# A change to a kernel

A Trainium2 kernel in raw Bass. Each change is traced through the code before it is run; then its result is given, and at the end why.

## The inputs

From the reference program:

~~~python
kernel_name = 'mk_flamingo_gated_d1_seqx_r4_3ae2ac'
~~~

The reference program's inputs, by name, type and shape:

~~~text
x: float32 [8, 512, 256]
ctx_1024: float32 [8, 512, 256]
g_xattn: float32 [1]
g_ffn: float32 [1]
L0_xattn_Wq: float32 [256, 256]
L0_xattn_bq: float32 [256]
L0_xattn_Wk: float32 [256, 256]
L0_xattn_bk: float32 [256]
L0_xattn_Wv: float32 [256, 256]
L0_xattn_bv: float32 [256]
L0_xattn_Wo: float32 [256, 256]
L0_xattn_bo: float32 [256]
L0_ffn_clip_x: float32 [1]
L0_ffn_clip_down: float32 [1]
L0_ffn_w_gate: float32 [704, 256]
L0_ffn_w_up: float32 [704, 256]
L0_ffn_w_down: float32 [256, 704]
~~~

## The kernel

This version passes the check below. Parts that the changes do not touch are left out, as marked.

~~~python
from contextlib import ExitStack
import concourse.bass as bass
from concourse import mybir
F32 = mybir.dt.float32
BF16 = mybir.dt.bfloat16
I16 = mybir.dt.int16
ALU = mybir.AluOpType
ACT = mybir.ActivationFunctionType
AX = mybir.AxisListType
RMAX = bass.bass_isa.ReduceOp.max
P = 128
B, S, D, H = 8, 512, 256, 16
DK = D // H
NC = S // P
DC = D // P
CT = B * P
BANK = 512
# ... lines 18 to 40 left out
def copy_rows(sp, k_stack, q_stack, what, k_copied, q_copied, heads=slice(0, H)):
# ... lines 42 to 45 left out
def bcast_rows(vec, n):
    return vec.rearrange("(a n) -> a n", a=1).to_broadcast([P, n])
# ... lines 48 to 55 left out
class Chain:
    def __init__(self, eng, sem):
        self.eng, self.sem, self.n = eng, sem, 0
    def __call__(self, ins):
        self.n += 1
        ins.then_inc(self.sem, 1)
        self.eng.wait_ge(self.sem, self.n)
KRING = 4
PARTS = 3
NT = NC * B
# ... lines 66 to 71 stand in the diff
    if even is not None:
        sp.dma_start(even[0:HALF], rows(k_stack, 2 * p)).then_inc(loaded, 16)
    if both is not None:
        for j in range(2):
            sp.dma_start(both[j * HALF:(j + 1) * HALF], rows(q_stack, 2 * p + j)).then_inc(loaded, 16)
    if odd is not None:
        sp.dma_start(odd[HALF:P], rows(k_stack, 2 * p + 1)).then_inc(loaded, 16)
def prepare(nc, sem, x, ctx_in, wq, bq, wk, bk, wv, bv, wg, wu, wd, k_stack, q_stack, keep):
    wT, wd_T, w_scale, wd_row = keep["wT"], keep["wd_T"], keep["w_scale"], keep["wd_row"]
    stacked, vpad, xb, cb, drow, drq = (keep[n] for n in ("stacked", "vpad", "xb", "cb", "drow", "drq"))
# ... lines 82 to 84 left out
    with ExitStack() as es:
        def sb(name, shape, dt=F32):
            return es.enter_context(nc.sbuf_tensor(name, shape, dt))
# ... lines 88 to 93 left out
        wq_s = sb("wq_s", [P, DC, D])
        wk_s = sb("wk_s", [P, DC, D])
        wv_s = sb("wv_s", [P, DC, D])
        bv_s = sb("bv_s", [P, D])
        rest = sb("rest", [P, UB, BANK])
        parts = sb("parts", [P, GB, 3, CT], BF16)
        wrow = sb("wrow", [P, 2 * IC, D])
        wrq = sb("wrq", [P, 2 * IC, D], BF16)
        wq_p = sb("wq_p", [P, DC, D])
        wk_p = sb("wk_p", [P, DC, D])
# ... lines 104 to 114 left out
        psT = es.enter_context(nc.psum_tensor("psT", [P, 2, BANK], F32))
        psP = es.enter_context(nc.psum_tensor("psP", [P, PSLOTS, BANK], F32))
        psV = es.enter_context(nc.psum_tensor("psV", [P, 2, BANK], F32))
        s = {n: sem(n) for n in (
            "wk_loaded", "wq_loaded", "b_loaded", "v_w_loaded", "ffn_w_loaded", "v_projected", "v_stored", "id_f", "id_b", "ones_set", "var_ready", "root_ready",
# ... lines 120 to 122 left out
        x_loaded = [sem(f"x_loaded{i}") for i in range(2)]
        c_loaded = [sem(f"c_loaded{i}") for i in range(2)]
# ... lines 125 to 157 left out
        with nc.Block() as block:
            @block.sync
            def _(sp):
                def load_ctx(c):
                    sp.dma_start(cb[:, c % 2], c_v[c]).then_inc(c_loaded[c % 2], 16)
                def load_x(c):
                    sp.dma_start(xb[:, c % 2], x_v[c]).then_inc(x_loaded[c % 2], 16)
# ... lines 165 to 173 left out
                sp.dma_start(bv_s[:], bcast_rows(bv, D)).then_inc(s["v_w_loaded"], 16)
                load_ctx(1)
                load_x(1)
                for i, w in enumerate((wg, wu)):
# ... lines 178 to 183 left out
                for c in range(NC):
# ... lines 185 to 188 left out
                    for g in range(GROUPS):
# ... lines 190 to 200 left out
                        h0 = dc * (H // DC)
                        for r in written:
                            sp.dma_start(stack[c, h0:h0 + H // DC, r * DK:(r + 1) * DK, :].rearrange("h d x -> d h x"),
# ... lines 204 to 207 left out
            def _(pool):
                pool.memset(ones[:], 1.0).then_inc(s["ones_set"], 1)
# ... lines 210 to 212 left out
                pool.memset(keep["zero_w"][:], 0.0).then_inc(s["zeros_set"], 1)
                for u in range(NC * UN):
                    g, n = u // 2, u % 2
                    col = slice(n * BANK, (n + 1) * BANK)
                    pool.wait_ge(s["part2_ready"], u + 1)
                    nc.gpsimd.tensor_tensor(parts[:, g % GB, 2, col], rest[:, u % UB, :], parts[:, g % GB, 1, col],
# ... lines 219 to 223 left out
                pool.memset(vpad.rearrange("p c b (r e d) -> p (c b r) e d", e=3, d=DK)[:, :, 1, :], 0.0
                            ).then_inc(s["v_zeroed"], 1)
            @block.tensor
            def _(pe):
# ... lines 228 to 248 left out
                def project(c, i):
# ... lines 250 to 259 left out
                    for kc in range(DC):
                        last = nc.tensor.matmul(psP[:, u % PSLOTS, :], w_p[:, kc, dc * P:(dc + 1) * P],
                                                aT[:, kc, n * BANK:(n + 1) * BANK],
                                                start=kc == 0, stop=kc == DC - 1)
                    last.then_inc(s["projected"], 1)
                def project_v(v):
                    c, b2 = v // (B // 2), v % (B // 2)
# ... lines 267 to 270 left out
                    for j in range(2):
                        b = 2 * b2 + j
                        for kc in range(DC):
                            last = nc.tensor.matmul(psV[:, v % 2, j * D:(j + 1) * D],
                                                    cT[:, c % 2, kc, b * P:(b + 1) * P], wv_s[:, kc, :],
                                                    start=kc == 0, stop=kc == DC - 1)
# ... lines 277 to 297 left out
                pe.wait_ge(s["ones_set"], 1)
# ... lines 299 to 316 left out
                pe.wait_ge(s["ones_set"], 1)
# ... lines 318 to 322 left out
            def _(act):
# ... lines 324 to 326 left out
                def copy_ctx(k):
# ... lines 328 to 332 left out
                    nc.scalar.activation(cT[:, c % 2, w // 2, (w % 2) * BANK:(w % 2 + 1) * BANK],
                                         psT[:, k % 2, :], ACT.Copy).then_inc(s["c_copied"], 1)
                def store_weights(t):
                    act.wait_ge(s["w_turned"], t + 1)
                    if t < 2 * IC:
                        nc.scalar.activation(
                            wT[:, t // IC, :, (t % IC) * P:(t % IC + 1) * P],
                            psT[:, t % 2, :].bitcast(BF16)[:, 0:2 * P].rearrange("p (c n) -> p c n", n=P),
                            ACT.Copy).then_inc(s["w_stored"], 1)
                    else:
                        nc.scalar.activation(wd_T[:, t - 2 * IC, :], psT[:, t % 2, :].bitcast(BF16)[:, 0:D],
                                             ACT.Copy).then_inc(s["w_stored"], 1)
                def second_part(u):
                    g, n = u // 2, u % 2
                    act.wait_ge(s["rest_ready"], u + 1)
                    nc.scalar.activation(parts[:, g % GB, 1, n * BANK:(n + 1) * BANK], rest[:, u % UB, :],
                                         ACT.Copy).then_inc(s["part2_ready"], 1)
                act.wait_ge(s["ones_set"], 1)
                nc.scalar.activation(warm[:], ones[:, 0:B], ACT.Sqrt).then_inc(s["warmed"], 1)
                def permute(w_p, w_s, loaded):
                    act.wait_ge(s[loaded], 16)
                    nc.scalar.activation(w_p[:].rearrange("p c (e d h) -> p (c e) d h", e=DC, d=DK),
                                         w_s[:].rearrange("p c (e h d) -> p (c e) d h", e=DC, d=DK),
                                         ACT.Copy).then_inc(s["w_permuted"], 1)
# ... lines 357 to 361 left out
                for c in range(NC):
                    for i in range(UN):
# ... lines 364 to 370 left out
                        nc.scalar.activation(parts[:, g % GB, 0, n * BANK:(n + 1) * BANK], psP[:, u % PSLOTS, :],
# ... lines 372 to 388 left out
                nc.scalar.activation(wd_row[:], psT[:, 0, 0:D], ACT.Copy).then_inc(s["w_stored"], 1)
            @block.vector
            def _(dve):
                step = Chain(dve, s["chain"])
                def variance(c):
                    xc = xb[:, c % 2]
                    dve.wait_ge(x_loaded[c % 2], 16 * (c // 2 + 1))
# ... lines 396 to 414 left out
                def copy_x(k):
# ... lines 416 to 419 left out
                    nc.vector.tensor_copy(xT[:, c % 2, w // 2, (w % 2) * BANK:(w % 2 + 1) * BANK],
                                          psT[:, k % 2, :]).then_inc(s["x_copied"], 1)
                def store_v(v):
                    c, b2 = v // (B // 2), v % (B // 2)
# ... lines 424 to 426 left out
                    for j in range(2):
                        last = nc.vector.tensor_tensor(
                            vpad[:, c, 2 * b2 + j, :].rearrange("p (r e d) -> p r e d", e=3, d=DK)[:, :, 0:3:2, :],
                            psV[:, v % 2, j * D:(j + 1) * D].rearrange("p (r e d) -> p r e d", e=2, d=DK),
# ... lines 431 to 469 left out
                for c in range(NC):
                    for i in range(UN):
# ... lines 472 to 477 left out
                        nc.vector.scalar_tensor_tensor(
                            out=rest[:, u % UB, :], in0=psP[:, u % PSLOTS, :], scalar=(bk_s, bq_s)[m][:, dc:dc + 1],
                            in1=parts[:, g % GB, 0, n * BANK:(n + 1) * BANK], op0=ALU.add, op1=ALU.subtract
# ... lines 481 to 496 left out
def maxima(nc, sem, k_stack, q_stack, keep):
    shift, stacked = keep["shift"], keep["stacked"]
    LANES = 2
# ... lines 500 to 503 left out
    COUPLES = H // 2
    with ExitStack() as es:
        def head_tile(name):
            return es.enter_context(nc.sbuf_tensor(name, [P, NC, CT], BF16))
# ... lines 508 to 510 left out
        copies = es.enter_context(nc.sbuf_tensor("copies", [P, RING, COPIED, LANES * S], BF16))
        high = es.enter_context(nc.sbuf_tensor("high", [P, NC, LANES * S], BF16))
        ps = es.enter_context(nc.psum_tensor("ps_max", [P, NC, LANES * S], F32))
        even_loaded, odd_loaded = ([sem(f"{n}{i}") for i in range(2)] for n in ("even_loaded", "odd_loaded"))
        scored, copied, direct, updated, tiles_zeroed, folded = (
            sem(n) for n in ("max_scored", "max_copied", "max_direct", "max_updated", "tiles_zeroed", "max_folded"))
        with nc.Block() as block:
            @block.sync
            def _(sp):
                early = list(EARLY_COPIES)
                for p in range(COUPLES):
                    if p >= 2:
                        sp.wait_ge(scored, 2 * (p - 1) * UNITS)
# ... lines 524 to 531 left out
                sp.wait_ge(scored, (H - 2) * UNITS)
                for h in range(H):
# ... lines 534 to 537 left out
            def _(pe):
                for g in range(H * GROUPS):
# ... lines 540 to 550 left out
                    for kc in range(NC):
                        if g and kc == COPIED:
                            pe.wait_ge(direct, g)
                        elif g:
                            pe.wait_ge(copied, g * COPIED + (kc + 1 - COPIED))
                        for j in range(LANES):
                            b = bp * LANES + j
                            last = nc.tensor.matmul(
                                ps[:, kc, j * S:(j + 1) * S], k_head[:, kc, b * P:(b + 1) * P],
                                q_both[p % 2].rearrange("p c (b q) -> p c b q", q=P)[:, :, b, :], start=True, stop=True)
                        last.then_inc(scored, 1)
            @block.gpsimd
            def _(pool):
                zeros = (k_odd[0], slice(0, HALF)), (k_even[1], slice(HALF, P)), (k_odd[1], slice(0, HALF))
                for n, (tile, rows) in enumerate(zeros):
# ... lines 566 to 569 left out
            def _(act):
                for g in range(H * GROUPS):
                    if g > RING:
                        act.wait_ge(updated, g - RING)
                    for kc in range(COPIED):
                        act.wait_ge(scored, g * NC + (kc + 1))
                        dst = copies[:, g % RING, kc, :] if g else high[:, kc, :]
                        nc.scalar.activation(dst, ps[:, kc, :], ACT.Copy).then_inc(copied, 1)
            @block.vector
            def _(dve):
                for g in range(H * GROUPS):
                    dve.wait_ge(scored, g * NC + NC)
                    if g == 0:
                        nc.vector.tensor_copy(high[:, COPIED, :], ps[:, COPIED, :]).then_inc(direct, 1)
                        continue
                    dve.wait_ge(direct, g)
                    nc.vector.tensor_tensor(high[:, COPIED, :], ps[:, COPIED, :], high[:, COPIED, :], ALU.max
# ... lines 587 to 592 left out
                dve.wait_ge(updated, GROUPS * H - 1)
                dve.wait_ge(direct, GROUPS * H)
                nc.vector.tensor_tensor(shift[:], high[:, :, 0:S], high[:, :, S:2 * S], ALU.max).then_inc(folded, 1)
def store_sums(sp, rows_out, out_s, stored, some=range(B)):
    for b in some:
        rows = slice(32 * (b % (B // 2)), 32 * (b % (B // 2) + 1))
        sp.dma_start(rows_out[:, :, b, :].rearrange("a (r p) q -> p (a r) q", p=32),
                     out_s[rows, :].rearrange("p (r b q) -> p r b q", b=2, q=P)[:, :, b // (B // 2), :]).then_inc(stored, 16)
def attend(nc, sem, k_stack, q_stack, out_parts, ffn_small, x_first, keep):
    vpad, shift, ks, qs, out_s = keep["vpad"], keep["shift"], keep["ks"], keep["qs"], keep["out_s"]
    k_loaded, q_loaded, stored = keep["k_loaded"], keep["q_loaded"], keep["stored"]
    HB = B // 2
    STEPS = NC * H
    ALL = NC * STEPS
    PAIRS = H // 2
    CHUNK = NC * PAIRS
    ALL_PAIRS = NC * CHUNK
    LAG = 10
# ... lines 611 to 617 stand in the diff
    STORE_AT = 26
    BANK_PAIRS = BANK_HEADS // 2
    GATHER_AT = [LAG - PAIRS + BANK_PAIRS * (j + 1) for j in range(BANKS)]
    Q_STEPS = {STEPS - H + h + 2 * h // 3: h for h in range(H)}
    POOL_BLOCKS = (8, 14, 13, 13, 13, 13, 13, 13)
    END_BLOCKS = 6
    GROUPS = ((0, 1), (2, 3), (4, 5), (6,), (7,))
    def pool_share(p):
        return END_BLOCKS if p >= ALL_PAIRS - PAIRS else POOL_BLOCKS[p % PAIRS]
    def groups(r):
        for group in GROUPS:
            p = r * PAIRS + group[0]
# ... lines 630 to 636 left out
    FIRST_PRESET = 4 * LAG + 4
    def preset(n):
        return n % 4 == 0 and FIRST_PRESET <= n < 4 * ALL_PAIRS
    def shift_at(qc, kc):
        return keep["shift"][:, kc, bass.ds(qc * P, P)].rearrange("p (a q) -> p a q", a=1)
    with ExitStack() as es:
        def sb(name, shape, dt=F32):
            return es.enter_context(nc.sbuf_tensor(name, shape, dt))
        e = sb("e", [P, RING, QP, BLOCKS, 2])
        partial = sb("partial", [P, QP, len(GROUPS) + 1, 2])
# ... lines 647 to 655 stand in the diff
                                       "bo_split"))
        def e_at(p, z0, z1):
            return e[:, p % RING, :, z0:z1, :]
        def by_pairs(vec, n):
            return vec.rearrange("p (q a i) -> p q a i", a=1, i=2).to_broadcast([P, QP, n, 2])
        with nc.Block() as block:
            @block.sync
            def _(sp):
                def chunk(qc, first, last):
                    for i in range(STEPS):
# ... lines 666 to 669 left out
                        sp.wait_ge(scored, qc * (2 * STEPS) + (2 * i + 2))
                        nxt = (i + KRING) % STEPS
                        late = qc * STEPS + i
                        if first and nxt and nxt % H == 0:
                            sp.wait_ge(keep["k_copied"][nxt // H], copied_pieces(0, nxt // H))
                        sp.dma_start(ks[:, nxt % KRING, :], k_stack[nxt // H, nxt % H]
                                     ).then_inc(k_loaded[nxt % KRING], 16)
                        if late in LATE_STEPS:
                            what, half = LATE_STEPS[late]
                            copy_rows(sp, k_stack, q_stack, what, keep["k_copied"], keep["q_copied"],
                                      slice(half * PAIRS, (half + 1) * PAIRS))
# ... lines 681 to 689 left out
                def store(qc, b):
                    if b == 0:
                        sp.wait_ge(gathered, BANKS * (qc + 1))
                    store_sums(sp, out_parts[bass.ds(qc, 1)], out_s, stored, (b,))
                wo, bo, *scalars = ffn_small
                sp.dma_start(out_s[:, 0:D], bcast_rows(bo, D)).then_inc(bo_loaded, 16)
                chunk(0, True, False)
                for qc in range(1, NC - 1):
                    chunk(qc, False, False)
                chunk(NC - 1, False, True)
# ... lines 700 to 711 stand in the diff
                    kc, h = i // H, i % H
                    n = qc * (2 * STEPS) + 2 * i + half
                    bank = ps[n % SCORES]
                    if half == 0:
                        pe.wait_ge(k_loaded[i % KRING], (qc * (STEPS // KRING) + (i // KRING + 1)) * 16)
                        if kc == 0:
                            pe.wait_ge(q_loaded[h], (qc + 1) * 16)
                    if n >= SCORES:
                        pe.wait_ge(exped, n - SCORES + 1)
                    if preset(n):
                        pe.wait_ge(shift_set, (n - FIRST_PRESET) // 4 + 1)
                    else:
                        nc.tensor.matmul(bank[:], minus[:], shift_at(qc, kc).to_broadcast([P, HB, P]),
                                         start=True, stop=False, skip_group_check=True)
                    for j in range(HB):
                        b = half * HB + j
                        last = nc.tensor.matmul(bank[:, j * P:(j + 1) * P], ks[:, i % KRING, b * P:(b + 1) * P],
                                                qs[:, h, b * P:(b + 1) * P], start=False, stop=j == HB - 1,
                                                skip_group_check=True)
                    last.then_inc(scored, 1)
                def times_v(p):
                    pe.wait_ge(pool_scaled, p + 1)
                    pe.wait_ge(dve_scaled, p + 1)
# ... lines 735 to 750 stand in the diff
                    for j in range(CHUNK):
                        for half in range(4):
                            scores(qc, 2 * j + half // 2, half % 2)
                        if LAG <= j < LAG + PAIRS and (j - LAG) % BANK_PAIRS == 0:
                            bank = (j - LAG) // BANK_PAIRS
                            if not first:
                                pe.wait_ge(gathered, BANKS * (qc - 1) + bank + 1)
                            clear(bank)
                        if j >= LAG or not first:
                            times_v(qc * CHUNK + j - LAG)
# ... lines 761 to 774 stand in the diff
                        if p >= RING:
                            act.wait_ge(multiplied, p - RING + 1)
                        for half in range(4):
                            n = 4 * p + half
                            act.wait_ge(scored, n + 1)
                            nc.scalar.activation(
                                e_at(p, half * HB, (half + 1) * HB).rearrange("p q z i -> p z q i"),
                                ps[n % SCORES][:].rearrange("p (z q i) -> p z q i", z=HB, i=2),
                                ACT.Exp, scale=DK ** -0.5).then_inc(exped, 1)
                            if preset(n + SCORES - 1):
                                act.wait_ge(exped, n)
                                nc.scalar.activation(ps[(n - 1) % SCORES][:].rearrange("p (b q) -> p b q", q=P),
                                                     shift_at((p + 1) // CHUNK, (p + 1) % CHUNK // PAIRS).to_broadcast([P, HB, P]),
                                                     ACT.Copy, scale=-1.0).then_inc(shift_set, 1)
                        if j in GATHER_AT and not first:
                            if j == GATHER_AT[0]:
                                if qc >= 2:
                                    act.wait_ge(stored, 16 * B * (qc - 1))
                                else:
                                    act.wait_ge(bo_split, BO_STEPS)
# ... lines 795 to 802 left out
            def _(pool):
                def split_bias():
                    step = Chain(pool, bo_split)
                    left, parts = out_s[:, 0:D], keep["bo_parts"]
                    mid, low = slice(32, 64), slice(64, 96)
                    pool.wait_ge(bo_loaded, 16)
                    step(nc.gpsimd.tensor_copy(parts[:], left[0:96]))
                    nc.gpsimd.tensor_tensor(left[mid], left[mid], parts[mid], ALU.subtract)
                    step(nc.gpsimd.tensor_tensor(left[low], left[low], parts[low], ALU.subtract))
                    nc.gpsimd.tensor_copy(parts[mid], left[mid])
# ... lines 813 to 818 stand in the diff
                    if p % PAIRS == 0:
                        pool.wait_ge(recip_ready, r + 1)
                    share = pool_share(p)
                    part = e_at(p, 0, share)
                    nc.gpsimd.tensor_tensor(part, part, by_pairs(recip[:, r % 2, :], share), ALU.mult
                                            ).then_inc(pool_scaled, 1)
            @block.vector
            def _(dve):
                def scale(p):
                    r = p // PAIRS
                    if p % PAIRS == 0:
                        dve.wait_ge(recip_copied, r + 1)
                    share = pool_share(p)
                    part = e_at(p, share, BLOCKS)
                    nc.vector.tensor_tensor(part, part, by_pairs(recip_v[:, (r % 2) * P:(r % 2 + 1) * P], BLOCKS - share),
                                            ALU.mult).then_inc(dve_scaled, 1)
                def add_up(p, n, k):
                    dve.wait_ge(exped, 4 * (p + n))
# ... lines 837 to 839 left out
                def invert(r, n):
# ... lines 841 to 846 left out
                    if r >= 2:
                        dve.wait_ge(pool_scaled, (r - 1) * PAIRS)
                    nc.vector.reciprocal(recip[:, r % 2, :], summed[:]).then_inc(recip_ready, 1)
                    dve.wait_ge(recip_ready, r + 1)
                    nc.vector.tensor_copy(recip_v[:, (r % 2) * P:(r % 2 + 1) * P], recip[:, r % 2, :]
                                          ).then_inc(recip_copied, 1)
                for r in range(NC * NC):
                    for k, (p, n) in enumerate(groups(r)):
                        if r:
                            if k == 0:
                                dve.wait_ge(sum_done, groups_before(r) + r)
                            if p % PAIRS < PAIRS - 1:
                                for i in range(n):
                                    scale(p + i - PAIRS)
                                if p % PAIRS + n == PAIRS - 1:
                                    scale(p + n - PAIRS)
                        add_up(p, n, k)
# ... lines 864 to 872 stand in the diff
    PAIRS = B // 2
    PAIR_ITEMS = 2 * IC - 1
    ITEMS = NB // 2 * PAIR_ITEMS
    def first_item(n):
        return n // 2 * PAIR_ITEMS + (n % 2) * (IC - 1)
    def items_of(n):
# ... lines 879 to 884 left out
    with ExitStack() as es:
        def sb(name, shape, dt=F32):
            return es.enter_context(nc.sbuf_tensor(name, shape, dt))
# ... lines 888 to 891 left out
        x2 = sb("x2", [P, NT, D])
        xn = sb("xn", [P, NT, D])
        xmax = sb("xmax", [P, NB])
        amax = sb("amax", [P, 4])
        x_scale = sb("x_scale", [P, 3])
        h_scale = sb("h_scale", [P, 3])
        hmax = sb("hmax", [P, NB // 2 * PAIR_ITEMS // 2])
# ... lines 899 to 912 stand in the diff
            if n:
                pe.wait_ge(s["rounded"], DC * (n - 1) + m + 1)
# ... lines 915 to 932 stand in the diff
                @block.sync
                def _(sp):
                    for c in range(NC):
                        if c:
                            sp.dma_start(x2[:, c * B:(c + 1) * B, :], x_v[c]).then_inc(x_loaded[c], 16)
                        else:
                            store_sums(sp, out_parts[NC - 1:NC], keep["out_s"], keep["stored"])
                        if c == 1:
                            sp.wait_ge(keep["stored"], 16 * B * NC)
                            sp.dma_start(oT[:, NC - 1], out_parts[NC - 1].rearrange("(m p) b q -> p m (b q)", p=P)
# ... lines 943 to 949 stand in the diff
                        t = slice(2 * n, 2 * n + 2)
                        if n % PAIRS == 0:
                            pool.wait_ge(x_loaded[c], 16)
                        pool.wait_ge(s["y_scaled"], n + 1)
                        nc.gpsimd.tensor_tensor(x2[:, t, :], xn[:, t, :], x2[:, t, :] if c else keep["x_first"][:, t, :],
                                                ALU.add).then_inc(s["x2_ready"], 1)
                    pool.wait_ge(s["xmax_ready"], 1)
# ... lines 957 to 979 stand in the diff
                        turn(pe, 0, m)
                    pe.wait_ge(s["y_scaled"], NT // 2)
                    pe.wait_ge(s["xmax_ready"], 1)
                    spin(nc, 3, psY[:, 0, :], wT[:, 0, 0, 0:P], wT[:, 0, 0, 0:BANK])
                @block.scalar
                def _(act):
                    act.wait_ge(keep["small_loaded"], 16 * 5)
                    nc.scalar.activation(tanh_g[:], gates[:, 0:2], ACT.Tanh).then_inc(s["tanh_ready"], 1)
# ... lines 988 to 994 stand in the diff
                    def root_of(c):
                        act.wait_ge(s["var_ready"], c + 1)
                        t = slice(c * B, (c + 1) * B)
                        nc.scalar.activation(root[:, t], ve[:, t], ACT.Sqrt).then_inc(s["root_ready"], 1)
                    def normal(n):
                        act.wait_ge(s["shift_ready"], n // 2 + 1)
# ... lines 1001 to 1004 left out
                    for c in range(NC):
                        for b2 in range(PAIRS):
                            scaled(c * PAIRS + b2)
                            if c and b2 == 1:
# ... lines 1009 to 1017 left out
                def _(dve):
                    step = Chain(dve, s["chain1"])
                    def statistics(n):
                        dve.wait_ge(s["x2_ready"], n + 1)
# ... lines 1022 to 1030 left out
                    def scale_and_shift(c):
# ... lines 1032 to 1040 left out
                        nc.vector.scalar_tensor_tensor(out=nbias[:, t], in0=mv[:, t, 0], scalar=-1.0, in1=newton[:, t],
                                                       op0=ALU.mult, op1=ALU.mult).then_inc(s["shift_ready"], 1)
# ... lines 1043 to 1047 left out
                    for c in range(NC):
                        for b2 in range(PAIRS):
                            statistics(c * PAIRS + b2)
                            if b2 == 1 and c:
                                scale_and_shift(c - 1)
                        variance(c)
                        if c == NC - 1:
                            dve.wait_ge(s["exp_ready"], 1)
# ... lines 1056 to 1061 left out
                    for k in range((NB - 1) * TB, NT):
# ... lines 1063 to 1075 left out
        with ExitStack() as e2:
            xi = e2.enter_context(nc.sbuf_tensor("xi", [P, 2, DC, BANK], I16))
            xqT = e2.enter_context(nc.sbuf_tensor("xqT", [P, 2, DC, BANK], BF16))
            sil = e2.enter_context(nc.sbuf_tensor("sil", [P, SB, BANK], F32))
            up = e2.enter_context(nc.sbuf_tensor("up", [P, 2, BANK], F32))
            ones_row = e2.enter_context(nc.sbuf_tensor("ones_row", [1, P], F32))
            top = e2.enter_context(nc.sbuf_tensor("top", [1, 1], F32))
            psG = e2.enter_context(nc.psum_tensor("psG", [P, GB, BANK], F32))
            psU = e2.enter_context(nc.psum_tensor("psU", [P, UB, BANK], F32))
            turned_max, spread_max = (psX[:, i, :] for i in range(2))
# ... lines 1086 to 1100 left out
            with nc.Block() as block:
                @block.scalar
                def _(act):
                    def rounds(n, m):
# ... lines 1105 to 1109 left out
                        nc.scalar.activation(xi[:, n % 2, m], psX[:, m], ACT.Copy, scale=x_scale[:, 2:3]
# ... lines 1111 to 1113 left out
                    for n in range(NB):
                        for i, k in enumerate(items_of(n)):
# ... lines 1116 to 1121 left out
                            if by_pool(k):
# ... lines 1123 to 1125 left out
                                nc.scalar.activation(up[:, m % 2, :], psU[:, k % UB, :], ACT.Copy,
# ... lines 1127 to 1142 left out
                def _(dve):
# ... lines 1144 to 1149 left out
                    def part_max(part):
                        wait_product(dve, 2 * part + 1)
                        return nc.vector.tensor_reduce(hmax[:, part:part + 1], hs[:, 2 * part:2 * part + 2], AX.XY, ALU.max,
# ... lines 1153 to 1155 left out
                    for n in range(NB):
                        for i, k in enumerate(items_of(n)):
                            j = tile_of(k)
                            if not by_pool(k):
                                dve.wait_ge(s["sil_ready"], k + 1)
                                nc.vector.scalar_tensor_tensor(
                                    out=hs[:, k, :], in0=psU[:, k % UB, :],
# ... lines 1163 to 1178 left out
                def _(pool):
                    pool.memset(ones_row[:], 1.0).then_inc(s["ones_row_set"], 1)
                    for k in range(ITEMS):
                        if by_pool(k):
                            m = counts(k)[1]
                            pool.wait_ge(s["u_ready"], m + 1)
                            nc.gpsimd.tensor_tensor(hs[:, k, :], up[:, m % 2, :], sil[:, k % SB, :],
                                                    ALU.mult).then_inc(s["h_pool"], 1)
                @block.tensor
                def _(pe):
                    spin(nc, 4, psG[:, 1, :], wT[:, 0, 0, 0:P], wT[:, 0, 0, 0:BANK])
                    for n in range(NB):
                        pe.wait_ge(s["xqT_ready"], n + 1)
                        for i, k in enumerate(items_of(n)):
# ... lines 1193 to 1216 left out
                    spin(nc, 12, psX[:, 1, :], wT[:, 0, 0, 0:P], wT[:, 0, 0, 0:BANK])
# ... lines 1218 to 1224 left out
        turning.close()
        with ExitStack() as e3:
            RING = 2 * PAIR_ITEMS
            hq = e3.enter_context(nc.sbuf_tensor("hq", [P, RING, BANK], BF16))
            hi = e3.enter_context(nc.sbuf_tensor("hi", [P, PAIR_ITEMS, BANK], I16))
# ... lines 1230 to 1234 left out
            psD = e3.enter_context(nc.psum_tensor("psD", [P, 4, 2 * BANK], F32))
            with nc.Block() as block:
                @block.scalar
                def _(act):
                    for n in range(NB):
                        if n >= 2:
                            act.wait_ge(s["hq_ready"], n - 1)
                        for a, z in halves(n):
                            nc.scalar.activation(hi[:, in_ring(a, z, PAIR_ITEMS)], hs[:, a:z], ACT.Copy,
                                                 scale=h_scale[:, 2:3]).then_inc(s["h_rounded"], 1)
                @block.vector
                def _(dve):
# ... lines 1247 to 1251 left out
                    def scaled(n, half):
# ... lines 1253 to 1255 left out
                        nc.vector.tensor_tensor(
                            xn[:, t, :], psD[:, n % 4, half * BANK:(half + 1) * BANK].rearrange("p (t d) -> p t d", d=D),
                            row[:].rearrange("p (a d) -> p a d", a=1).to_broadcast([P, HALF, D]), ALU.mult
# ... lines 1259 to 1281 left out
                def _(pe):
                    spin(nc, 6, psD[:, 3, 0:BANK], wd_T[:, 0, 0:P], wd_T[:, 0:2, :])
                    for n in range(NB):
# ... lines 1285 to 1287 left out
                        for t in range(TB):
                            for j in range(IC - 1):
                                k = (halves(n)[0][0] + j) % RING
                                nc.tensor.matmul(psD[:, n % 4, t * D:(t + 1) * D], hq[:, k, t * P:(t + 1) * P],
# ... lines 1292 to 1294 left out
                            last = nc.tensor.matmul(psD[:, n % 4, t * D:(t + 1) * D], hq[rows, k, t * P:(t + 1) * P],
# ... lines 1296 to 1306 left out
def flamingo_block(nc, x, ctx_in, g_x, g_f, wq, bq, wk, bk, wv, bv, wo, bo, clip_x, clip_d, wg, wu, wd, out):
    k_stack = nc.dram_tensor("k_stack", [NC, H, P, CT], BF16, kind="Internal").ap()
    q_stack = nc.dram_tensor("q_stack", [NC, H, P, CT], BF16, kind="Internal").ap()
    out_parts = nc.dram_tensor("out_parts", [NC, D, B, P], F32, kind="Internal").ap()
    with ExitStack() as ctx:
        def sem(name):
            return ctx.enter_context(nc.semaphore(name))
        def sb(name, shape, dt):
            return ctx.enter_context(nc.sbuf_tensor(name, shape, dt))
        V_LEN = (H // 2) * 3 * DK
        sizes = (("qs", H * CT // 2), ("vpad", NC * B * V_LEN), ("ks", KRING * CT // 2), ("out_s", 4 * BANK))
        arena = sb("arena", [P, NT // TB * IC * BANK], F32)
# ... lines 1319 to 1322 left out
        assert at <= NT // TB * IC * BANK
        tokens = piece["qs"].rearrange("p (m i b d) -> p m i b d", m=2, i=2, d=D)
        keep = {
            "wT": sb("wT", [P, 2, DC, IC * P], BF16),
            "wd_T": sb("wd_T", [P, IC, D], BF16),
            "w_scale": sb("w_scale", [P, 2 * IC + DC], F32),
            "wd_row": sb("wd_row", [P, D], F32),
# ... lines 1330 to 1335 stand in the diff
            "out_s": piece["out_s"],
            "xb": tokens[:, 0], "cb": tokens[:, 1],
            "drow": piece["out_s"][:, 0:DC * I].rearrange("p (c n) -> p c n", n=I),
            "drq": piece["ks"].bitcast(BF16)[:, 0:DC * I].rearrange("p (c n) -> p c n", n=I),
            "oT": piece["qs"].rearrange("p (c m x) -> p c m x", c=NC, m=DC),
            "k_first": piece["qs"][:, 0:B * D].bitcast(BF16).rearrange("p (c x) -> p c x", c=NC),
            "q_first": piece["qs"][:, 2 * B * D:3 * B * D].bitcast(BF16).rearrange("p (c x) -> p c x", c=NC),
            "hs": arena[:].rearrange("p (k x) -> p k x", x=BANK),
            "k_loaded": [sem(f"k_loaded{i}") for i in range(KRING)],
            "q_loaded": [sem(f"q_loaded{h}") for h in range(H)],
            "o_loaded": [sem(f"o_loaded{c}") for c in range(NC)],
            "small_loaded": sem("small_loaded"),
            "x_first": piece["ks"].rearrange("p (b d) -> p b d", d=D),
            "x_loaded": [sem(f"x_again{c}") for c in range(NC)],
            "stored": sem("stored"),
        }
        with ExitStack() as att:
            keep["shift"] = att.enter_context(nc.sbuf_tensor("shift", [P, NC, S], BF16))
            keep["minus"] = att.enter_context(nc.sbuf_tensor("minus", [P, P], BF16))
            keep["zero_w"] = att.enter_context(nc.sbuf_tensor("zero_w", [P, P], BF16))
            keep["stacked"] = [sem(f"stacked{i}") for i in range(GB)]
            keep["first_loaded"] = sem("first_loaded")
            keep["k_copied"] = [sem(f"k_copied{c}") for c in range(NC)]
# ... lines 1359 to 1364 stand in the diff
_INS = ["x", "ctx_1024", "g_xattn", "g_ffn", "L0_xattn_Wq", "L0_xattn_bq", "L0_xattn_Wk", "L0_xattn_bk",
        "L0_xattn_Wv", "L0_xattn_bv", "L0_xattn_Wo", "L0_xattn_bo", "L0_ffn_clip_x", "L0_ffn_clip_down",
        "L0_ffn_w_gate", "L0_ffn_w_up", "L0_ffn_w_down"]
def kernel(**inputs):
    import numpy as _np
    import concourse.bacc as _bacc
# ... lines 1371 to 1374 left out
    for name in _INS:
        a = _np.ascontiguousarray(inputs[name])
        arrays[f"in_{name}_dram"] = a
        args.append(nc.dram_tensor(f"in_{name}_dram", a.shape, _mybir.dt.from_np(a.dtype), kind="ExternalInput").ap())
    out = nc.dram_tensor("out_dram", (B, S, D), F32, kind="ExternalOutput").ap()
# ... lines 1380 to 1382 left out
~~~

## The check

Each version is built for the chip and then run in the instruction-level simulator with its race detector on. The run must end, and the outputs must be finite and agree with the reference within bounds. A version can fail by a data race, a semaphore race, a deadlock, NaN or inf, wrong values, a read of memory that it has not written, or a refusal by the build. The simulator fills memory that was never written with NaN and refuses most reads of bytes that still belong to an earlier tile.

## Change 1, to the kernel above

~~~diff
--- before.py
+++ after.py
@@ -66,6 +66,8 @@
 TB = 4
 GB = 3
 HALF = P // 2
+SCORES = 3
+EARLY_ITEMS = SCORES + 1
 def load_pair(sp, p, k_stack, q_stack, even, odd, both, loaded):
     def rows(stack, h):
         return stack[:, h, 0:HALF, :].rearrange("c p x -> p c x")
@@ -611,7 +613,6 @@
     RING = 11
     BLOCKS = 2 * B
     QP = P // 2
-    SCORES = 3
     BO_STEPS = 5
     BANKS = 4
     BANK_HEADS = H // BANKS
@@ -647,9 +648,9 @@
         summed = sb("summed", [P, P])
         recip = sb("recip", [P, 2, P])
         minus, zero_w = keep["minus"], keep["zero_w"]
-        ps = [es.enter_context(nc.psum_tensor(f"ps_att{i}", [P, BANK], F32)) for i in range(SCORES)]
-        recip_v = es.enter_context(nc.psum_tensor("recip_v", [P, BANK], F32))
-        acc = es.enter_context(nc.psum_tensor("acc", [P, 4 * BANK], F32))
+        banks = [keep["psX"][:, 0, :], keep["psX"][:, 1, :]] + [keep["psY"][:, i, :] for i in range(SCORES + 2)]
+        banks.append(es.enter_context(nc.psum_tensor("acc_last", [P, BANK], F32))[:])
+        acc, ps, recip_v = banks[0:2] + banks[-2:], banks[2:2 + SCORES], banks[2 + SCORES]
         (scored, exped, sum_done, recip_ready, recip_copied, pool_scaled, dve_scaled, multiplied,
          gathered, shift_set, bo_loaded, bo_split) = (sem(n) for n in ("scored", "exped", "sum_done", "recip_ready",
                                        "recip_copied", "pool_scaled", "dve_scaled", "multiplied", "gathered", "shift_set", "bo_loaded",
@@ -700,12 +701,13 @@
                 sp.dma_start(keep["wo_s"][:], wo.rearrange("(c p) n -> p c n", p=P)).then_inc(keep["small_loaded"], 16)
                 for j, g in enumerate(scalars):
                     sp.dma_start(keep["gates"][:, j:j + 1], bcast_rows(g, 1)).then_inc(keep["small_loaded"], 16)
-                sp.wait_ge(scored, 2 * ALL)
-                sp.dma_start(keep["x_first"], x_first).then_inc(keep["x_loaded"][0], 16)
                 for c in range(NC - 1):
+                    sp.wait_ge(scored, 2 * (ALL - H + H // NC * (c + 1)))
                     sp.wait_ge(stored, 16 * B * (c + 1))
                     sp.dma_start(keep["oT"][:, c], out_parts[c].rearrange("(m p) b q -> p m (b q)", p=P)
                                  ).then_inc(keep["o_loaded"][c], 16)
+                sp.wait_ge(scored, 2 * ALL)
+                sp.dma_start(keep["x_first"], x_first).then_inc(keep["x_loaded"][0], 16)
             @block.tensor
             def _(pe):
                 def scores(qc, i, half):
@@ -735,16 +737,16 @@
                     kc, pair = p % CHUNK // PAIRS, p % PAIRS
                     for odd in range(2):
                         for b in range(B):
-                            col = (pair * 2 + b // HB) * P
+                            col = (pair % BANK_PAIRS * 2 + b // HB) * P
                             grp = 32 * (b % HB)
                             v_col = pair * 3 * DK + DK * odd
                             z = odd * B + b
-                            last = nc.tensor.matmul(acc[grp:grp + 32, col:col + P], vpad[:, kc, b, v_col:v_col + 32],
+                            last = nc.tensor.matmul(acc[pair // BANK_PAIRS][grp:grp + 32, col:col + P], vpad[:, kc, b, v_col:v_col + 32],
                                                     e_at(p, z, z + 1), start=False, stop=False,
                                                     skip_group_check=True)
                     last.then_inc(multiplied, 1)
                 def clear(j):
-                    nc.tensor.matmul(acc[:, j * BANK:(j + 1) * BANK], zero_w[:],
+                    nc.tensor.matmul(acc[j][:], zero_w[:],
                                      zero_w[:, 0:1].to_broadcast([P, BANK]), start=True, stop=False,
                                      skip_group_check=True)
                 def chunk(qc, first):
@@ -761,14 +763,23 @@
                 chunk(0, True)
                 for qc in range(1, NC):
                     chunk(qc, False)
-                for p in range(ALL_PAIRS - LAG, ALL_PAIRS):
+                pe.wait_ge(keep["ones_set"], 1)
+                pe.wait_ge(bo_split, BO_STEPS)
+                pe.wait_ge(keep["small_loaded"], 16 * 5)
+                pe.wait_ge(exped, 4 * ALL_PAIRS)
+                pe.wait_ge(keep["o_loaded"][0], 16)
+                for n, p in enumerate(range(ALL_PAIRS - LAG, ALL_PAIRS)):
+                    if n < SCORES:
+                        project_item(nc, n, ps[n], keep)
                     times_v(p)
+                pe.wait_ge(dve_scaled, ALL_PAIRS)
+                project_item(nc, SCORES, recip_v, keep)
             @block.scalar
             def _(act):
                 def gather(qc, j):
                     act.wait_ge(multiplied, (qc + 1) * CHUNK - PAIRS + BANK_PAIRS * (j + 1))
                     part = slice(j * BANK, (j + 1) * BANK)
-                    nc.scalar.activation(out_s[:, part], acc[:, part], ACT.Copy).then_inc(gathered, 1)
+                    nc.scalar.activation(out_s[:, part], acc[j][:], ACT.Copy).then_inc(gathered, 1)
                 def chunk(qc, first):
                     for j in range(CHUNK):
                         p = qc * CHUNK + j
@@ -813,6 +824,7 @@
                     step(nc.gpsimd.tensor_copy(parts[low], left[low]))
                     step(nc.gpsimd.tensor_tensor(left[low], left[low], parts[low], ALU.subtract))
                     step(nc.gpsimd.tensor_copy(parts[low], left[low]))
+                pool.memset(keep["ones_w"][:], 1.0 / 32).then_inc(keep["ones_set"], 1)
                 split_bias()
                 for p in range(ALL_PAIRS):
                     r = p // PAIRS
@@ -864,9 +876,20 @@
                     invert(r, len(list(groups(r))))
                 for p in range(ALL_PAIRS - PAIRS, ALL_PAIRS):
                     scale(p)
+def project_item(nc, n, bank, keep):
+    ones_w, bo_parts, oT, wo_s = keep["ones_w"], keep["bo_parts"], keep["oT"], keep["wo_s"]
+    c, b2 = n // (B // 2), n % (B // 2)
+    nc.tensor.matmul(bank[:], ones_w[:], bo_parts[:].rearrange("p (a d) -> p a d", a=1).to_broadcast([PARTS * 32, 2, D]),
+                     start=True, stop=False, skip_group_check=True)
+    for j in range(2):
+        b = 2 * b2 + j
+        for m in range(DC):
+            last = nc.tensor.matmul(bank[:, j * D:(j + 1) * D], oT[:, c, m, b * P:(b + 1) * P], wo_s[:, m, :],
+                                    start=False, stop=m == DC - 1, skip_group_check=True)
+    last.then_inc(keep["y_ready"], 1)
 def ffn(nc, sem, x, out_parts, out, keep):
     wT, wd_T, w_scale, wd_row = keep["wT"], keep["wd_T"], keep["w_scale"], keep["wd_row"]
-    wo_s, bo_parts, gates, oT, hs = keep["wo_s"], keep["bo_parts"], keep["gates"], keep["oT"], keep["hs"]
+    gates, oT, hs = keep["gates"], keep["oT"], keep["hs"]
     x_v = x.rearrange("b (c p) d -> c p b d", p=P)
     o_v = out.rearrange("b (c p) d -> c p b d", p=P)
     NB = NT // TB
@@ -899,14 +922,13 @@
         gscale = sb("gscale", [P, 2 * IC])
         row = sb("row", [P, D])
         s = {n: sem("f_" + n) for n in (
-            "exp_ready", "tanh_ready", "ones_set", "y_scaled", "y_ready", "x2_ready", "shift_ready",
+            "exp_ready", "tanh_ready", "y_scaled", "x2_ready", "shift_ready",
             "xn_ready", "var_ready", "root_ready", "xmax_ready", "xmax_all", "rounded", "xn_turned",
             "xqT_ready", "gu_ready", "sil_ready", "u_ready", "h_dve", "h_pool", "hmax_ready", "hmax_turned", "top_ready", "ones_row_set", "id_f", "hmax_all", "h_rounded",
             "hq_ready", "down_ready", "down_used", "sum_ready", "chain1", "chain2")}
         x_loaded = keep["x_loaded"]
         written = sem("f_written")
-        turning = ExitStack()
-        psX = turning.enter_context(nc.psum_tensor("psX", [P, DC, BANK], F32))
+        turning, psX = keep["turning"], keep["psX"]
         def turn(pe, n, m):
             if n >= NB:
                 return
@@ -915,18 +937,17 @@
             for k in range(TB):
                 last = nc.tensor.transpose(psX[:, m, k * P:(k + 1) * P], xn[:, n * TB + k, m * P:(m + 1) * P], ident_f[:])
             last.then_inc(s["xn_turned"], 1)
-        with ExitStack() as e1:
+        with keep["projecting"] as e1:
             def sb1(name, shape, dt=F32):
                 return e1.enter_context(nc.sbuf_tensor(name, shape, dt))
-            ones_w = sb1("ones_w", [PARTS * 32, P], BF16)
             stats = sb1("stats4", [P, NT, 6])
             mv = sb1("mv4", [P, NT, 2])
             root = sb1("root4", [P, NT])
             rstd = sb1("rstd4", [P, NT])
             nbias = sb1("nbias", [P, NT])
             spare = sb1("spare", [P, 1])
-            SLOTS = 5
-            psY = e1.enter_context(nc.psum_tensor("psY", [P, SLOTS, BANK], F32))
+            SLOTS = SCORES + 2
+            psY = keep["psY"]
             psS = e1.enter_context(nc.psum_tensor("psS", [P, 4, BANK // 4], F32))
             ve, tmp, newton = psS[:, 0, 0:NT], psS[:, 1, 0:NT], psS[:, 2, 0:NT]
             with nc.Block() as block:
@@ -943,7 +964,6 @@
                                          ).then_inc(keep["o_loaded"][NC - 1], 16)
                 @block.gpsimd
                 def _(pool):
-                    pool.memset(ones_w[:], 1.0 / 32).then_inc(s["ones_set"], 1)
                     add_identity(pool, ident_f[:], 1.0, s["id_f"])
                     for n in range(NT // 2):
                         c = n // PAIRS
@@ -957,23 +977,13 @@
                     nc.gpsimd.partition_all_reduce(amax[:, 1:2], amax[:, 0:1], P, RMAX).then_inc(s["xmax_all"], 1)
                 @block.tensor
                 def _(pe):
-                    pe.wait_ge(s["ones_set"], 1)
-                    pe.wait_ge(keep["small_loaded"], 16 * 5)
-                    for n in range(NT // 2):
-                        c, b2 = n // PAIRS, n % PAIRS
+                    for n in range(EARLY_ITEMS, NT // 2):
+                        c = n // PAIRS
                         if n >= SLOTS:
                             pe.wait_ge(s["y_scaled"], n - SLOTS + 1)
-                        nc.tensor.matmul(psY[:, n % SLOTS, :], ones_w[:], bo_parts[:].rearrange("p (a d) -> p a d", a=1)
-                                         .to_broadcast([PARTS * 32, 2, D]), start=True, stop=False, skip_group_check=True)
-                        if b2 == 0:
+                        if n % PAIRS == 0:
                             pe.wait_ge(keep["o_loaded"][c], 16)
-                        for j in range(2):
-                            b = 2 * b2 + j
-                            for m in range(DC):
-                                last = nc.tensor.matmul(psY[:, n % SLOTS, j * D:(j + 1) * D],
-                                                        oT[:, c, m, b * P:(b + 1) * P], wo_s[:, m, :], start=False,
-                                                        stop=m == DC - 1, skip_group_check=True)
-                        last.then_inc(s["y_ready"], 1)
+                        project_item(nc, n, psY[:, n % SLOTS, :], keep)
                     pe.wait_ge(s["id_f"], 2)
                     pe.wait_ge(s["xn_ready"], 1)
                     for m in range(DC):
@@ -988,7 +998,7 @@
                     nc.scalar.activation(minus_exp[:], gates[:, 2:4], ACT.Exp, scale=-1.0).then_inc(s["exp_ready"], 1)
                     act.wait_ge(s["tanh_ready"], 1)
                     def scaled(n):
-                        act.wait_ge(s["y_ready"], n + 1)
+                        act.wait_ge(keep["y_ready"], n + 1)
                         nc.scalar.activation(xn[:, 2 * n:2 * n + 2, :],
                                              psY[:, n % SLOTS, :].rearrange("p (a d) -> p a d", a=2), ACT.Copy,
                                              scale=tanh_g[:, 0:1]).then_inc(s["y_scaled"], 1)
@@ -1330,6 +1340,9 @@
             "wo_s": sb("wo_s", [P, DC, D], F32),
             "bo_parts": sb("bo_parts", [PARTS * 32, D], BF16),
             "gates": sb("gates", [P, 4], F32),
+            "ones_w": sb("ones_w", [PARTS * 32, P], BF16),
+            "ones_set": sem("ones_w_set"),
+            "y_ready": sem("y_ready"),
             "vpad": piece["vpad"].rearrange("p (c b n) -> p c b n", b=B, n=V_LEN),
             "ks": piece["ks"].bitcast(BF16).rearrange("p (k x) -> p k x", k=KRING),
             "qs": piece["qs"].bitcast(BF16).rearrange("p (h x) -> p h x", h=H),
@@ -1359,6 +1372,9 @@
             keep["q_copied"] = [sem(f"q_copied{c}") for c in range(NC)]
             prepare(nc, sem, x, ctx_in, wq, bq, wk, bk, wv, bv, wg, wu, wd, k_stack, q_stack, keep)
             maxima(nc, sem, k_stack, q_stack, keep)
+            keep["turning"], keep["projecting"] = ExitStack(), ExitStack()
+            keep["psX"] = keep["turning"].enter_context(nc.psum_tensor("psX", [P, DC, BANK], F32))
+            keep["psY"] = keep["projecting"].enter_context(nc.psum_tensor("psY", [P, SCORES + 2, BANK], F32))
             attend(nc, sem, k_stack, q_stack, out_parts, (wo, bo, g_x, g_f, clip_x, clip_d),
                    x[:, 0:P, :].rearrange("b p d -> p b d"), keep)
         ffn(nc, sem, x, out_parts, out, keep)
~~~

### Trace

1. Hunks in order.
   - Module level gains `SCORES = 3` and `EARLY_ITEMS = 4`; the local `SCORES` goes.
   - `ps`, `recip_v` and `acc` become views of `psX`, `psY` and `acc_last`.
   - The sync tail loads `oT[:, c]` earlier and `x_first` later.
   - `times_v`, `clear` and `gather` index `acc` as a list.
   - The tensor tail gains five waits, items 0..2 between `times_v` calls, and item 3.
   - Pool sets `ones_w` in `attend`.
   - `project_item` is new.
   - `ffn` loses `ones_w`, two semaphores, two PSUM allocations and two PE waits, and starts at item 4.
   - `keep` gains `ones_w`, `ones_set`, `y_ready`, the two stacks, `psX` and `psY`.

2. PSUM count. `psX` is `[P, DC, BANK]`, 2 banks; `psY` is `[P, 5, BANK]`, 5 banks; `acc_last` is 1. The total is 8, the whole memory by the Trainium skill's PSUM page. `banks` is X0, X1, Y0..Y4, last. So `acc` = X0, X1, Y4, last; `ps` = Y0, Y1, Y2; `recip_v` = `banks[5]` = Y3. No bank appears twice. The `maxima` tensor `ps_max` (8 banks) closes before `psX` is entered. `acc_last` closes with `attend`, and `psS` takes that bank. `psS` leaves with `psY` on the `projecting` stack, and `turning.close()` stays after `e2`. Nesting is last-in first-out.

3. `acc` indexing. Old column: `(pair * 2 + b // HB) * P`. New: bank `pair // 2`, column `(pair % 2 * 2 + b // 4) * 128`. Pair 0: bank 0, columns 0 and 128. Pair 3: bank 1, 256 and 384. Pair 7: bank 3, 256 and 384, ending at 512. These equal the old places; `gather` writes the same `out_s` part. Closed.

4. Do the early `oT` loads overwrite live `qs`? `qs` has 16 heads of 1024 bf16; `oT[:, c]` is 2048 fp32, so 4 heads: c=0 covers heads 0..3, c=1 4..7, c=2 8..11. The guard is `2 * (ALL - H + H // NC * (c + 1))`, with ALL = 256: 488, 496, 504. The last kc covers steps 240..255, head = step % 16, two increments a step. 488 means steps through 243, so heads 0..3 have had their final use; 496 and 504 match similarly. The skill's TensorE page has matmuls end in program order, so the count covers earlier reads. The q loads of the last chunk were awaited by PE before those scores. `out_parts[c]` is guarded by the `stored` wait, kept. `x_first` still waits for 512, so `ks` is free. Closed.

5. Can the new waits deadlock? PE reaches the tail with `multiplied` at 118 (last in-loop p is 96 + 31 - 10 = 117). It then asks `exped` for 512. The last exp pair p = 127 needs `multiplied` at 127 - 11 + 1 = 117, which 118 meets. All 512 scores are issued before the tail. At this tail wait the ring has a single spare. `o_loaded[0]` needs `scored` 488 and `stored` 128; the stores of chunk 0 are triggered from chunk 1. `small_loaded` needs 16 * 5: `wo` plus four scalars gives five DMAs, issued before the `oT` waits. `bo_split` reaches 5 by the five `step(...)` calls. No cycle appears.

6. Items 0..2 write `ps[0..2]`. Could ACT still be using those banks? The final exps n = 509, 510, 511 read Y2, Y0, Y1, and `exped` at 512 covers them. The negated shift copies into `ps` occur when `preset(n + 2)` holds, last n + 2 = 508, so n = 506; PE awaited `shift_set` before score 508. Nothing touches these banks afterwards in that block. ACT gathers `acc` in X0, X1, Y4 or last: other banks, so no collision. Each item begins with `start=True`, which clears only its own bank, leaving the open `acc` groups intact.

7. Item 3 writes Y3, the `recip_v` bank. DVE reads it in `scale` and writes it in `invert`. Scale count: groups of 2, 2, 2, 1 give scales for 0..6, and `p % PAIRS + n == PAIRS - 1` with p = 6... 6 + 1 = 7 gives the eighth; 15 rounds and the closing loop give 16 * 8 = 128. `dve_scaled` at 128 follows every copy into the bank, DVE being in order. Closed.

8. Operands. `ones_w` is memset by Pool, in SBUF, and PE waits `ones_set` at 1. `bo_parts` high, mid and low: the mid copy carries no increment of its own. Is it done when PE sees 5? Three later steps follow it on Pool; the skill says each Q7 core is strict FIFO and an instruction completes only when all eight cores finish, so a later completion covers it. `oT[:, 0]` is covered by `o_loaded[0]`, `wo_s` by `small_loaded`. The output `bank[:]` is 512 fp32, one bank; K = 96 bf16, then fp32 matmuls accumulate on set bits. Shapes equal the removed code.

9. Handover to `ffn`. `psY[:, n % 5]` for n = 0..3 is Y0..Y3, where the items lie. `y_ready` is 4 after `attend` and ACT waits n + 1 on the same semaphore. Item 4 goes into Y4 (formerly `acc[2]`), after the blocks change, and waits `o_loaded[1]`, since 4 % 4 == 0. Item 5 waits `y_scaled` at 1, so slot 0 is free. Items 8 and 12 wait c = 2 and 3. The removed PE waits for `ones_set` and `small_loaded` were made by PE earlier. Hidden `ffn` lines could name `s["y_ready"]`, though the diff replaces the visible consumer.

10. SBUF in `attend`, bytes per partition. The pieces sum to 32768 + 49152 + 8192 + 8192 = 98304; at IC = 6 the arena is also 98304, so IC is taken as 6. `e` 90112, `partial` 3072, `summed` 512, `recip` 1024: 193024 with the arena. `wT` 6144, `wd_T` 3072, `w_scale` 56, `wd_row` 1024, `wo_s` 2048, `bo_parts` 512, `gates` 16, `shift` 4096, `minus` and `zero_w` 512: 210504. With `ones_w` 256 it is 210760, against about 212992. It fits, by some 2 KiB. The totals of `prepare`, `maxima` and later `ffn` stages include left-out sizes; the growth there is 256 bytes.

11. Weighing. The riskiest new access is item 0..2 overwriting score banks inside the attention block; `pe.wait_ge(exped, 4 * ALL_PAIRS)` closes it, and the ring arithmetic 117 against 118 keeps it from hanging. The `oT` loads are closed by the per-chunk `scored` thresholds. No fault is found; the residual risk is a space limit or a name in unprinted lines. The forecast is that the version passes.

Verdict before the run: it passes the check (chance of passing: 87 in 100).

### Result

The version passed the check. It also gave the right result on a Trainium2 chip.

## Why change 1 passed

A near version read memory that it had not written, or went out of bounds:

~~~text
RuntimeError: Attempt to read data for psum tensor psY (id: 14) accessed memory that's potentially conflicting with
  - ps_att0 (line 652, 
~~~

From that version to this one (the hunks that bear on the fault; 2 others are left out):

~~~diff
--- before.py
+++ after.py
@@ -649,10 +649,7 @@
         recip = sb("recip", [P, 2, P])
         minus, zero_w = keep["minus"], keep["zero_w"]
-        def bank(name):
-            return es.enter_context(nc.psum_tensor(name, [P, BANK], F32))
-        acc = [bank("acc0"), bank("acc1")]
-        ps = [bank(f"ps_att{i}") for i in range(SCORES)]
-        recip_v = bank("recip_v")
-        acc += [bank("acc2"), bank("acc3")]
+        banks = [keep["psX"][:, 0, :], keep["psX"][:, 1, :]] + [keep["psY"][:, i, :] for i in range(SCORES + 2)]
+        banks.append(es.enter_context(nc.psum_tensor("acc_last", [P, BANK], F32))[:])
+        acc, ps, recip_v = banks[0:2] + banks[-2:], banks[2:2 + SCORES], banks[2 + SCORES]
         (scored, exped, sum_done, recip_ready, recip_copied, pool_scaled, dve_scaled, multiplied,
          gathered, shift_set, bo_loaded, bo_split) = (sem(n) for n in ("scored", "exped", "sum_done", "recip_ready",
@@ -932,6 +929,5 @@
         x_loaded = keep["x_loaded"]
         written = sem("f_written")
-        turning = ExitStack()
-        psX = turning.enter_context(nc.psum_tensor("psX", [P, DC, BANK], F32))
+        turning, psX = keep["turning"], keep["psX"]
         def turn(pe, n, m):
             if n >= NB:
@@ -942,5 +938,5 @@
                 last = nc.tensor.transpose(psX[:, m, k * P:(k + 1) * P], xn[:, n * TB + k, m * P:(m + 1) * P], ident_f[:])
             last.then_inc(s["xn_turned"], 1)
-        with ExitStack() as e1:
+        with keep["projecting"] as e1:
             def sb1(name, shape, dt=F32):
                 return e1.enter_context(nc.sbuf_tensor(name, shape, dt))
@@ -951,6 +947,6 @@
             nbias = sb1("nbias", [P, NT])
             spare = sb1("spare", [P, 1])
-            SLOTS = 5
-            psY = e1.enter_context(nc.psum_tensor("psY", [P, SLOTS, BANK], F32))
+            SLOTS = SCORES + 2
+            psY = keep["psY"]
             psS = e1.enter_context(nc.psum_tensor("psS", [P, 4, BANK // 4], F32))
             ve, tmp, newton = psS[:, 0, 0:NT], psS[:, 1, 0:NT], psS[:, 2, 0:NT]
@@ -1377,4 +1373,7 @@
             prepare(nc, sem, x, ctx_in, wq, bq, wk, bk, wv, bv, wg, wu, wd, k_stack, q_stack, keep)
             maxima(nc, sem, k_stack, q_stack, keep)
+            keep["turning"], keep["projecting"] = ExitStack(), ExitStack()
+            keep["psX"] = keep["turning"].enter_context(nc.psum_tensor("psX", [P, DC, BANK], F32))
+            keep["psY"] = keep["projecting"].enter_context(nc.psum_tensor("psY", [P, SCORES + 2, BANK], F32))
             attend(nc, sem, k_stack, q_stack, out_parts, (wo, bo, g_x, g_f, clip_x, clip_d),
                    x[:, 0:P, :].rearrange("b p d -> p b d"), keep)
~~~

The risk is handing PSUM from the attention block to `ffn` with live results in it. Items 0 to 3 are now computed inside `attend`, into `ps[n]` and `recip_v`, and `ffn` reads them back as `psY[:, n % SLOTS, :]`. The lines that keep this right allocate `psX` and `psY` before `attend` and make seven of the eight attention banks views of them, the eighth being `acc_last`: `acc, ps, recip_v = banks[0:2] + banks[-2:], banks[2:2 + SCORES], banks[2 + SCORES]`. So item n lies in `psY` bank n under the tensor's own name, and `ffn` uses `psY = keep["psY"]`.

The near version gave `ps_att0` and the others their own tensors in `attend`, ordered so that a later, separately allocated `psY` would likely fall on the same banks. The simulator refused the read: `psY` "accessed memory that's potentially conflicting with" `ps_att0`. The message shows that matching addresses did not suffice; the bytes still belonged to the tensor that wrote them.

Within `attend`, `pe.wait_ge(exped, 4 * ALL_PAIRS)` and `pe.wait_ge(dve_scaled, ALL_PAIRS)` free the four banks before the projections overwrite them.

The trace in hindsight. The forecast was right. Steps 2 and 9 decided it: the score banks and `recip_v` are views of `psY`, and items 0 to 3 lie in the first four banks of `psY`. Neither step named the ownership rule that the near version broke.

Step 1 counts five new waits in the tensor tail; the diff adds six, the sixth being `pe.wait_ge(dve_scaled, ALL_PAIRS)`, which step 7 relies on.

Step 8 holds in "an instruction completes only when all eight cores finish, so a later completion covers it": core k may start the next instruction while others still write, but each core takes its instructions in order and the later one completes only when all eight have finished it. The unsignalled mid copy uses `slice(32, 64)`; the later signalled steps shown use `slice(64, 96)`. Counted from each start partition, both use the same two cores, each FIFO.

Step 10 took IC as 6 by inference and left out sizes it could not see. The result settles the doubts about space and unprinted names.

To carry over. When a result is left in PSUM for a later block, check that the reader uses the same allocated tensor as the writer, since a read of it through a new tensor at the same banks is refused by the simulator; check also that the banks' earlier reads and writes are ordered before the result is written.
